# A change to a kernel

A Trainium2 kernel in Tile for eight cores. Each change is traced through the code before it is run; then its result is given, and at the end why.

## The inputs

From the reference program:

~~~python
kernel_name = 'mk_xattn_seq_d2_seqx_r2_06daf4'
~~~

The reference program's inputs, by name, type and shape, before any split over the cores:

~~~text
x: bfloat16 [8, 512, 1024]
ctx_2048: bfloat16 [8, 512, 1024]
L0_xattn_Wq: bfloat16 [64, 512]
L0_xattn_bq: bfloat16 [64]
L0_xattn_Wk: bfloat16 [64, 512]
L0_xattn_bk: bfloat16 [64]
L0_xattn_Wv: bfloat16 [512, 512]
L0_xattn_bv: bfloat16 [512]
L1_xattn_theta_w: bfloat16 [256, 512]
L1_xattn_theta_b: bfloat16 [256]
L1_xattn_phi_w: bfloat16 [256, 512]
L1_xattn_phi_b: bfloat16 [256]
L1_xattn_g_w: bfloat16 [256, 512]
L1_xattn_g_b: bfloat16 [256]
L1_xattn_w_w: bfloat16 [512, 256]
L1_xattn_w_b: bfloat16 [512]
L1_xattn_bn_gamma: bfloat16 [512]
L1_xattn_bn_beta: bfloat16 [512]
L1_xattn_bn_mean: bfloat16 [512]
L1_xattn_bn_var: bfloat16 [512]
~~~

## The kernel

This version passes the check below.

~~~python
from concourse import bass, mybir
from concourse.libnrt import (
    PhysicalAddress,
    get_dma_mask_from_physical,
    logical_to_physical_core_id,
)
from concourse.masks import make_identity
BF = mybir.dt.bfloat16
F32 = mybir.dt.float32
ACT = mybir.ActivationFunctionType
ALU = mybir.AluOpType
AX = mybir.AxisListType
PSUM = bass.MemoryType.PSUM
ET = mybir.EngineType
W = 256
NCH = 1024 // W
NB = 4
NS = 2
def input_shard_spec():
    s = (("core_a", "core_b", "hbm"), None, None)
    return {"x": s, "ctx_2048": s}
class Op:
    def __init__(self, name, engs, deps, emit, slot=None, reads=None, nslot=1, mode="", lat=0.0):
        self.name, self.engs, self.emit, self.slot, self.nslot, self.mode = name, engs, emit, slot, nslot, mode
        self.lat = lat
        self.deps = list(deps)
        self.users = []
        self.readers = []
        self.prio = None
        self.reads = reads
        if reads is not None:
            reads.readers.append(self)
            self.deps.append(reads)
        for d in self.deps:
            if isinstance(d, Op):
                d.users.append(self)
class Plan:
    def __init__(self):
        self.ops = []
        self.by = {}
    def add(self, name, engs, deps, emit, **kw):
        op = Op(name, engs, deps, emit, **kw)
        self.ops.append(op)
        self.by[name] = op
        return op
    @staticmethod
    def pe_scale(t):
        return 1.63 if t < 5.0 else 0.82 if t < 8.4 else 1.0
    def schedule(self, order):
        for i, n in enumerate(order):
            self.by[n].prio = float(i)
        assert all(o.prio is not None for o in self.ops if "PE" in o.engs), [
            o.name for o in self.ops if "PE" in o.engs and o.prio is None
        ]
        def prio(o):
            if o.prio is None:
                o.prio = min([prio(u) for u in o.users], default=1e6) - 0.01
            return o.prio
        for o in self.ops:
            prio(o)
        free = {"PE": 0.6, "DVE": 0.5, "ACT": 3.2, "POOL": 8.0, "SP": 6.2, "NET": 0.0}
        slots = {"b": [[0.0, None] for _ in range(NB)], "s": [[0.0, None] for _ in range(NS)]}
        todo = list(self.ops)
        fin, out = {}, []
        mode = ""
        def ready(o, e):
            t = 0.0
            for d in o.deps:
                if isinstance(d, Op):
                    if d not in fin:
                        return None
                    f, de = fin[d]
                    lat = 0.0 if (de == "PE" and e == "PE") else 0.2 if de == "PE" else 0.13
                    t = max(t, f + lat)
                else:
                    t = max(t, d)
            if o.slot:
                got = []
                for k, (ft, owner) in enumerate(slots[o.slot]):
                    if owner is not None:
                        if any(r not in fin for r in owner.readers):
                            continue
                        ft = max([fin[r][0] + 0.13 for r in owner.readers], default=fin[owner][0])
                    got.append((ft, k))
                if len(got) < o.nslot:
                    return None
                got = sorted(got)[: o.nslot]
                o.cand = [k for _, k in got]
                t = max(t, got[-1][0])
            return t
        while todo:
            best = None
            for e in free:
                rs = [(r, o) for o in todo if e in o.engs for r in (ready(o, e),) if r is not None]
                if not rs:
                    continue
                t0 = max(free[e], min(r for r, _ in rs))
                eps = 0.02 if e == "PE" else 0.08
                r, o = min(((r, o) for r, o in rs if r <= t0 + eps), key=lambda x: x[1].prio)
                st = max(r, free[e])
                if best is None or st < best[0]:
                    best = (st, e, o)
            assert best, [o.name for o in todo]
            st, e, o = best
            dur = o.engs[e]
            if len(o.engs) > 1:
                for e2, d2 in o.engs.items():
                    s2 = max(free[e2], ready(o, e2))
                    if s2 + d2 < st + dur - 1e-9:
                        st, e, dur = s2, e2, d2
            if o.slot:
                ready(o, e)
                for k in o.cand:
                    slots[o.slot][k][1] = o
                o.place = o.cand
            if e == "PE":
                if o.mode != mode:
                    st += 0.11
                mode = o.mode
                dur *= self.pe_scale(st)
            free[e] = st + dur
            fin[o] = (st + dur + o.lat, e)
            todo.remove(o)
            out.append((st, len(out), o, e))
        out.sort(key=lambda x: x[:2])
        return out
def kernel(tc, ins, outs):
    nc = tc.nc
    with (
        tc.tile_pool(name="wp", bufs=1) as wp,
        tc.tile_pool(name="ps", bufs=1, space=PSUM) as ps,
    ):
        with tc.manual_schedule(engines={ET.PE, ET.Activation, ET.DVE, ET.Pool, ET.SP}):
            och, seq = compute(tc, ins, wp, ps)
        gather(tc, wp, och, seq, outs[0])
def compute(tc, ins, wp, ps):
    nc = tc.nc
    pe, act, dve, pool, sp = nc.tensor, nc.scalar, nc.vector, nc.gpsimd, nc.sync
    ENG = {"NET": None, "PE": pe, "ACT": act, "DVE": dve, "POOL": pool, "SP": sp}
    def sb(shape, dt, name):
        return wp.tile(shape, dt, name=name)
    x2a = [sb([128, 4, 256], BF, f"x2_{j}") for j in range(4)]
    x1a, x1b = (sb([128, 4, 512], BF, n) for n in ("x1_01", "x1_23"))
    x2 = [x[:] for x in x2a]
    x1 = [x[:, :, lo : lo + 256] for x in (x1a, x1b) for lo in (0, 256)]
    x2r = ins["ctx_2048"][0].rearrange("(t p) n -> p t n", p=128)
    x1r = ins["x"][0].rearrange("(t p) n -> p t n", p=128)
    wvo = sb([64, 512], BF, "wvo")
    wvc = sb([128, 4, 64], BF, "wvc")
    pgT = sb([128, 4, 512], BF, "pgT")
    thT = sb([128, 4, 256], BF, "thT")
    wqT = sb([128, 4, 64], BF, "wqT")
    wkT = sb([128, 4, 64], BF, "wkT")
    ww = sb([128, 4, 256], BF, "ww")
    pgb = sb([128, 512], BF, "pgb")
    va = sb([32, 128], BF, "va")
    vb = sb([32, 128], BF, "vb")
    warm = sb([128, 128], BF, "warm")
    dve.memset(warm[:], 0.0)
    dve.memset(va[:], 0.0)
    dve.memset(vb[:], 0.0)
    dve.memset(x2a[1][:, 0, 0:64], 0.0)
    at = {"wpa": 3.38, "x2_0": 2.95, "wpb": 4.8, "wk": 6.05, "pbb": 3.75, "x2_1": 4.35, "x2_2": 5.75, "x2_3": 6.85, "wq": 10.1,
          "x1_0": 9.5, "x1_1": 9.5, "wg": 7.75, "pgb": 5.7, "va": 5.8, "wth": 11.1, "vb": 11.1, "wvs": 9.8}
    def load_T(key, dst):
        sp.dma_start_transpose(out=dst, in_=ins[key][:, :])
    def load_b(key, lo):
        pool.dma_start(out=pgb[:, lo : lo + 256], in_=ins[key][:].partition_broadcast(128))
    phi = ins["L1_xattn_phi_w"]
    def load_x2(e, j):
        e.dma_start(out=x2a[j][:], in_=x2r[:, :, j * 256 : (j + 1) * 256])
    load_x2(sp, 0)
    sp.dma_start_transpose(out=pgT[:, :, 0:128], in_=phi[0:128, :])
    load_x2(act, 1)
    sp.dma_start_transpose(out=pgT[:, :, 128:256], in_=phi[128:256, :])
    load_x2(sp, 2)
    load_T("L0_xattn_Wk", wkT[:])
    act.copy(x2a[3][:, 0, 0:8], x2a[0][:, 0, 0:8])
    load_x2(act, 3)
    act.copy(x1a[:, 0, 0:8], pgT[:, 0, 128:136])
    act.dma_start(out=x1a[:], in_=x1r[:, :, 0:512])
    load_T("L1_xattn_g_w", pgT[:, :, 256:512])
    load_T("L0_xattn_Wq", wqT[:])
    load_T("L1_xattn_theta_w", thT[:])
    ident = sb([128, 128], BF, "ident")
    make_identity(nc, ident[:])
    load_b("L1_xattn_phi_b", 0)
    for i, key in enumerate(("L0_xattn_bq", "L0_xattn_bk")):
        pool.dma_start(out=va[i : i + 1, 0:64], in_=ins[key].rearrange("(t p) -> t p", t=1))
    pool.dma_start(out=va[2:6, :], in_=ins["L1_xattn_bn_var"].rearrange("(t p) -> t p", p=128))
    load_b("L1_xattn_g_b", 256)
    rows = [
        ("L0_xattn_bv", 4), ("L1_xattn_theta_b", 2), ("L1_xattn_w_b", 4),
        ("L1_xattn_bn_gamma", 4), ("L1_xattn_bn_beta", 4), ("L1_xattn_bn_mean", 4),
    ]
    r0, vo = 0, {}
    for i, (key, n) in enumerate(rows):
        if i == 2:
            pid = pool.partition_id()
            mine_rows = bass.ds(pid * 64, 64)
            pool.dma_start(out=wvo[:], in_=ins["L0_xattn_Wv"][mine_rows, :])
            pool.dma_start(out=wvc[:], in_=ins["L0_xattn_Wv"].rearrange("(t p) c -> p t c", p=128)[:, :, mine_rows])
        pool.dma_start(out=vb[r0 : r0 + n, :], in_=ins[key].rearrange("(t p) -> t p", p=128))
        vo[key] = r0
        r0 += n
    plan = Plan()
    add = plan.add
    live = {}
    def bank(op, shape, dt):
        ts = [
            ps.tile(shape, dt, name=f"{op.slot}{k}_{op.name}{i}", tag=f"{op.slot}{k}") for i, k in enumerate(op.place)
        ]
        live[op.name] = ts if op.nslot > 1 else ts[0]
        return live[op.name]
    def cp(e, d, s):
        if e is act:
            act.copy(d, s)
        else:
            e.tensor_copy(d, s)
    COPY = {"DVE": 0.6, "ACT": 0.48}
    COPYT = {"DVE": 0.34, "ACT": 0.48}
    def late(n, dst, src, dur, lat=2.2, transpose=False):
        go = sp.dma_start_transpose if transpose else sp.dma_start
        at[n] = add("ld_" + n, {"SP": dur}, [Ke[-1]], lambda e, op: go(out=dst, in_=src), lat=lat)
        at[n].prio = len(at) - 20.0
    def late_loads():
        late("ww", ww[:], ins["L1_xattn_w_w"].rearrange("(t p) c -> p t c", p=128), 0.8)
        late("x1_2", x1b[:], x1r[:, :, 512:1024], 1.6)
        at["x1_3"] = at["x1_2"]
    pre = sb([128, 1], F32, "pre")
    act.activation(pre[:], warm[:, 0:1], ACT.Exp)
    def group(name, deps, dur, shape, dt, mms, slot="b", **kw):
        def emit(e, op):
            p = bank(op, shape, dt)
            mms(p)
        return add(name, {"PE": dur}, deps, emit, slot=slot, **kw)
    def evac(name, g, engs, f, deps=()):
        return add(name, engs, deps, lambda e, op: f(e, live[g.name]), reads=g)
    def warm_up(name, n):
        def mms(p):
            for _ in range(n):
                pe.matmul(p[:], warm[:], warm[:], start=True, stop=True)
        group(name, [], 0.066 * n, [128, 128], F32, mms)
    warm_up("wu0", 27)
    vca = sb([128, 6], F32, "vca")
    inv = sb([128, 4], F32, "inv")
    dup = add("dup", {"DVE": 0.1}, [at["va"]], lambda e, op: dve.tensor_copy(va[0:2, 64:128], va[0:2, 0:64]))
    g = group("veca", [dup], 0.05, [128, 32], BF, lambda p: pe.transpose(p[:], va[:], ident[0:32, 0:32]))
    vcae = evac("vcae", g, {"DVE": 0.1}, lambda e, p: dve.tensor_copy(vca[:], p[:, 0:6]))
    half = sb([128, 4], F32, "half")
    dve.memset(half[:], -0.5)
    def inv_std(e, op):
        pool.tensor_scalar(inv[:], vca[:, 2:6], 1e-5, None, ALU.add)
        pool.tensor_tensor(inv[:], inv[:], half[:], ALU.pow)
    i3 = add("inv", {"POOL": 0.4}, [vcae], inv_std)
    K = sb([128, 512], BF, "K")
    Q = sb([128, 512], BF, "Q")
    Ks = sb([128, 512], BF, "Ks")
    def qk_evac(dst, bi):
        def ev(e, p):
            if e is act:
                act.activation(dst, p[:], ACT.Identity, bias=vca[:, bi : bi + 1])
            else:
                dve.tensor_scalar(dst, p[:], vca[:, bi : bi + 1], None, ALU.add)
        return ev
    QKC = {"DVE": 0.4, "ACT": 0.36}
    Ke, Qe = [], []
    def kmm(ps2):
        for h in range(2):
            for t in range(4):
                for u in range(2):
                    pe.matmul(
                        ps2[h][u * 64 : u * 64 + 64, :], wkT[:, t, :], x2[h + 2 * u][:, t, :], start=t == 0, stop=t == 3
                    )
    g = group("K", [at["x2_3"], at["wk"]], 1.1, [128, 256], F32, kmm, nslot=2, mode="col")
    for h in range(2):
        Ke.append(evac(f"K{h}e", g, QKC,
                       lambda e, p, h=h: qk_evac(K[:, h * 256 : (h + 1) * 256], 1)(e, p[h]), [vcae]))
    def swap(e, op):
        sp.dma_start(out=Ks[64:128, :], in_=K[0:64, :])
        act.dma_start(out=Ks[0:64, :], in_=K[64:128, :])
    Ke.append(add("Ksw", {"SP": 0.6}, list(Ke), swap, lat=0.0))
    Ke[-1].prio = -100.0
    kland = add("Kland", {"NET": 2.0}, [Ke[-1]], lambda e, op: None)
    late_loads()
    vcb = sb([128, 22], F32, "vcb")
    sc = sb([128, 4], F32, "sc")
    cst = sb([128, 4], F32, "cst")
    wws = sb([128, 4, 256], BF, "wws")
    def col(key, i=0, n=1):
        return vcb[:, vo[key] + i : vo[key] + i + n]
    g = group("vecb", [at["vb"]], 0.05, [128, 32], BF, lambda p: pe.transpose(p[:], vb[:], ident[0:32, 0:32]))
    vcbe = evac("vcbe", g, {"DVE": 0.1}, lambda e, p: dve.tensor_copy(vcb[:], p[:, 0:22]))
    bvc = sb([128, 4], BF, "bvc")
    bvce = evac("bvce", g, {"DVE": 0.1}, lambda e, p: dve.tensor_copy(bvc[:], p[:, 0:4]))
    thb = sb([128, 2], F32, "thb")
    def thbv(p):
        for o in range(2):
            for t in range(4):
                pe.matmul(
                    p[:, o : o + 1], thT[:, t, o * 128 : (o + 1) * 128], bvc[:, t : t + 1], start=t == 0, stop=t == 3
                )
    g = group("thbv", [bvce, at["wth"]], 0.4, [128, 2], F32, thbv)
    thbe = evac("thbe", g, {"DVE": 0.1},
                lambda e, p: dve.tensor_add(thb[:], p[:], col("L1_xattn_theta_b", 0, 2)), [vcbe])
    def fold(e, op):
        pool.tensor_mul(sc[:], col("L1_xattn_bn_gamma", 0, 4), inv[:])
        pool.tensor_sub(cst[:], col("L1_xattn_w_b", 0, 4), col("L1_xattn_bn_mean", 0, 4))
        pool.tensor_mul(cst[:], cst[:], sc[:])
        pool.tensor_add(cst[:], cst[:], col("L1_xattn_bn_beta", 0, 4))
        pool.tensor_add(cst[:], cst[:], col("L0_xattn_bv", 0, 4))
        pool.tensor_scalar(sc[:], sc[:], 1.0 / 1024, None, ALU.mult)
        for t in range(4):
            pool.tensor_scalar(wws[:, t, :], ww[:, t, :], sc[:, t : t + 1], 1.0, ALU.mult, ALU.mult)
    fo = add("fold", {"POOL": 2.6}, [vcbe, i3, at["ww"]], fold)
    mine = sb([128, 6, 64], BF, "mine")
    every = sb([128, 8, 6, 64], BF, "every")
    def fmm(p):
        for o in range(2):
            for t in range(4):
                pe.matmul(p[:, o, :], thT[:, t, o * 128 : (o + 1) * 128], wvc[:, t, :], start=t == 0, stop=t == 3)
    g = group("F", [at["wth"], at["wvs"]], 0.35, [128, 2, 64], F32, fmm)
    f1 = evac("Fe", g, {"DVE": 0.25, "ACT": 0.27}, lambda e, p: cp(e, mine[:, 0:2, :], p[:]))
    def wmm(p):
        for t in range(4):
            pe.transpose(p[:, t, :], wvo[:, t * 128 : (t + 1) * 128], ident[0:64, 0:64])
    g = group("wvT", [at["wvs"]], 0.2, [128, 4, 64], BF, wmm)
    f2 = evac("wvTe", g, {"DVE": 0.25, "ACT": 0.27}, lambda e, p: cp(e, mine[:, 2:6, :], p[:]))
    def share(e, op):
        with tc.collective(replica_groups=[list(range(8))], shared_outs=[every[:]], sems=1) as cc:
            (recv,) = cc.sems
            ev, mi = every[:].rearrange("p r a b -> p r (a b)"), mine[:].rearrange("p a b -> p (a b)")
            cc.remote_dma_broadcast_einops(ev, mi, remote_sem=recv, repeat="R p f -> S p R f")
            cc.wait_inc(recv, 16, acquire=[every[:]])
    bc = add("bc", {"POOL": 1.0}, [f1, f2], share)
    land = add("land", {"NET": 2.9}, [bc], lambda e, op: None)
    F = sb([128, 2, 8, 64], BF, "F")
    fc = add("Fc", {"DVE": 0.45}, [land],
             lambda e, op: dve.tensor_copy(F[:], every[:, :, 0:2, :].rearrange("p r u i -> p u r i")))
    wT = sb([128, 4, 2, 128], BF, "wT")
    wTe2 = add("wT", {"SP": 1.15}, [fo, land], lambda e, op: sp.dma_start_transpose(
        out=wT[:].rearrange("p o t c -> p (o t) c"), in_=wws[:].rearrange("p o i -> p (o i)")), lat=2.0)
    for h in range(2):
        def qmm(p, h=h):
            for t in range(4):
                for u in range(2):
                    pe.matmul(
                        p[u * 64 : u * 64 + 64, :], wqT[:, t, :], x1[2 * h + u][:, t, :], start=t == 0, stop=t == 3
                    )
        g = group(f"Q{h}", [at[f"x1_{2 * h}"], at[f"x1_{2 * h + 1}"], at["wq"]], 0.56, [128, 256], F32, qmm, mode="col")
        Qe.append(evac(f"Q{h}e", g, QKC, qk_evac(Q[:, h * 256 : (h + 1) * 256], 0), [vcae]))
    PG = sb([128, 8, 512], BF, "PG")
    def xt(j, t):
        return x2[j // 2][:, t, (j % 2) * 128 : (j % 2) * 128 + 128]
    PGe = []
    for j in range(8):
        halves = (("pa", 0, 128, "wpa"), ("pb", 128, 256, "wpb")) if j < 4 else (("p", 0, 256, "wpb"),)
        for n, lo, hi, w in (*halves, ("g", 256, 512, "wg")):
            def pgmm(p, j=j, lo=lo, hi=hi):
                for t in range(4):
                    pe.matmul(p[:], xt(j, t), pgT[:, t, lo:hi], start=t == 0, stop=t == 3)
            def pge(e, p, j=j, lo=lo, hi=hi):
                dve.tensor_add(PG[:, j, lo:hi], p[:], pgb[:, lo:hi])
            g = group(f"PG{n}{j}", [at[f"x2_{j // 2}"], at[w]], 0.263 * (hi - lo) / 128, [128, hi - lo], F32, pgmm)
            PGe.append(evac(f"PG{n}{j}e", g, {"DVE": 0.06 + 0.29 * (hi - lo) / 256}, pge, [at["pgb" if n == "g" else "pbb"]]))
    PT = sb([128, 8, 1024], BF, "PT")
    PTe = {}
    sgroup = {}
    for pr in range(4):
        def smm(ss, pr=pr):
            for kk in (K, Ks):
                for v in range(2):
                    lo = 64 * v
                    h = v if kk is K else 1 - v
                    pe.matmul(
                        ss[v][:, h * 512 : (h + 1) * 512], Q[lo : lo + 64, pr * 128 : (pr + 1) * 128],
                        kk[lo : lo + 64, :], start=True, stop=True,
                    )
        sgroup[pr] = group(f"S{pr}", [*Ke, kland, Qe[pr // 2]], 0.55, [128, 1024], F32, smm, slot="s", nslot=2, mode="row")
    for i in (0, 2, 1, 3, 4, 6, 5, 7):
        P = sb([128, 1024], BF, f"P{i}")
        nm, sm, rs = (sb([128, 1], F32, f"{n}{i}") for n in ("nm", "sm", "rs"))
        Pn = sb([128, 1024], BF, f"Pn{i}")
        g, v = sgroup[i // 4 * 2 + i % 2], i // 2 % 2
        mx = evac(f"mx{i}", g, {"DVE": 1.14},
                  lambda e, s, nm=nm, v=v: dve.tensor_reduce(nm[:], s[v][:], AX.X, ALU.max, negate=True))
        ex = evac(f"ex{i}", g, {"ACT": 1.1},
                  lambda e, s, P=P, nm=nm, sm=sm, v=v: act.activation(
                      P[:], s[v][:], ACT.Exp, bias=nm[:], accum_out=sm[:]),
                  [mx])
        d = add(f"D{i}", {"DVE": 0.1}, [ex], lambda e, op, rs=rs, sm=sm: dve.reciprocal(rs[:], sm[:]))
        d2 = add(f"N{i}", {"POOL": 1.09, "DVE": 0.42}, [d], lambda e, op, rs=rs, P=P, Pn=Pn: (
            e.tensor_scalar(Pn[:], P[:], rs[:], None, ALU.mult) if e is dve
            else e.tensor_scalar(Pn[:], P[:], rs[:], 1.0, ALU.mult, ALU.mult)))
        PTe[i] = add(f"T{i}", {"SP": 1.15}, [d2, land], lambda e, op, i=i, Pn=Pn: sp.dma_start_transpose(
            out=PT[:, :, i * 128 : (i + 1) * 128], in_=Pn[:]), lat=2.0)
        for op in (mx, ex, d, d2, PTe[i]):
            op.prio = i - 10.0
    MT = sb([128, 2, 256], BF, "MT")
    MTe = []
    for t in range(2):
        def mmm(p, t=t):
            for j in range(8):
                pe.matmul(
                    p[:], PG[:, j, 256 + t * 128 : 256 + (t + 1) * 128], PG[:, j, 0:256], start=j == 0, stop=j == 7
                )
        g = group(f"M{t}", PGe, 1.05, [128, 256], F32, mmm)
        MTe.append(evac(f"M{t}e", g, {"DVE": 0.33, "ACT": 0.27}, lambda e, p, t=t: cp(e, MT[:, t, :], p[:])))
    BT = sb([128, 2, 512], BF, "BT")
    BTe = []
    for t in range(2):
        def bmm(p, t=t):
            for u in range(2):
                pe.matmul(p[:], MT[:, u, t * 128 : (t + 1) * 128], wT[:, :, u, :], start=u == 0, stop=u == 1)
        g = group(f"B{t}", [*MTe, wTe2], 0.53, [128, 512], F32, bmm)
        BTe.append(evac(f"B{t}e", g, COPY, lambda e, p, t=t: cp(e, BT[:, t, :], p[:])))
    ET_ = sb([128, 4, 512], BF, "ET")
    Ee = []
    for t in range(4):
        def emm(p, t=t):
            for u in range(2):
                pe.matmul(p[:], F[:, u, 2 * t : 2 * t + 2, :].rearrange("p r i -> p (r i)"), BT[:, u, :], start=u == 0, stop=u == 1)
        def ee(e, p, t=t):
            dve.tensor_add(
                ET_[:, t, :].rearrange("p (r i) -> p r i", r=8), p[:].rearrange("p (r i) -> p r i", r=8),
                every[:, :, 2 + t, :],
            )
        g = group(f"E{t}", [fc, *BTe], 0.53, [128, 512], F32, emm)
        Ee.append(evac(f"E{t}e", g, {"DVE": 0.61}, ee))
    VT = sb([128, 8, 512], BF, "VT")
    VTe = []
    for c in range(4):
        VTe.append([])
        for h in range(2):
            def vmm(p, c=c, h=h):
                for j in range(4):
                    for t in range(4):
                        pe.matmul(
                            p[:, j, :], xt(4 * h + j, t), ET_[:, t, c * 128 : (c + 1) * 128], start=t == 0, stop=t == 3
                        )
            g = group(f"V{c}{h}", Ee, 1.06, [128, 4, 128], F32, vmm)
            VTe[c].append(evac(f"V{c}{h}e", g, COPY,
                               lambda e, p, c=c, h=h: cp(e, VT[:, 4 * h : 4 * h + 4, c * 128 : (c + 1) * 128], p[:])))
    pieces = {}
    och = [sb([128, 4, W], BF, f"och{k}") for k in range(NCH)]
    for k in range(NCH):
        th = sb([128, 2, W], BF, f"th_{k}")
        the = []
        for o in range(2):
            def thm(p, o=o, k=k):
                for t in range(4):
                    pe.matmul(p[:], thT[:, t, o * 128 : (o + 1) * 128], x1[k][:, t, :], start=t == 0, stop=t == 3)
            def thev(e, p, o=o, th=th):
                if e is act:
                    act.activation(th[:, o, :], p[:], ACT.Identity, bias=thb[:, o : o + 1])
                else:
                    dve.tensor_scalar(th[:, o, :], p[:], thb[:, o : o + 1], None, ALU.add)
            g = group(f"th{k}{o}", [at[f"x1_{k}"], at["wth"]], 0.53, [128, W], F32, thm)
            the.append(evac(f"the{k}{o}", g, {"DVE": 0.4, "ACT": 0.36}, thev, [thbe]))
        for c in range(4):
            halves = ((0, 128), (128, 256)) if k == NCH - 1 else ((0, W),)
            for a, b in halves:
                def om(p, k=k, c=c, th=th, a=a, b=b):
                    for o in range(2):
                        pe.matmul(
                            p[:], BT[:, o, c * 128 : (c + 1) * 128], th[:, o, a:b], start=o == 0, stop=False
                        )
                    for j in range(8):
                        pe.matmul(
                            p[:], VT[:, j, c * 128 : (c + 1) * 128], PT[:, j, k * W + a : k * W + b],
                            start=False, stop=j == 7,
                        )
                def oe(e, p, k=k, c=c, a=a, b=b):
                    dve.scalar_tensor_tensor(
                        out=och[k][:, c, a:b], in0=p[:], scalar=cst[:, c : c + 1], in1=x1[k][:, c, a:b],
                        op0=ALU.add, op1=ALU.add,
                    )
                n = f"{k}{c}" + ("b" if a else "")
                g = group(f"o{n}", [*VTe[c], *the, *BTe, PTe[2 * k], PTe[2 * k + 1]], 1.32 * (b - a) / W,
                          [128, b - a], F32, om)
                evac(f"oe{n}", g, {"DVE": 0.4}, oe, [fo]).prio = 0.0
                pieces[f"oe{n}"] = (k, c, a, b)
    order = (
        "PGp5 wvT PGg3 F V20 o30b PGpa2 PGpa3 E3 B1 PGpa0 V01 E2 E1 PGg1 Q0 o23 E0 M0 o12 o11 V21 PGg2 "
        "S2 V11 PGg4 S0 vecb PGpb2 PGpa1 o13 o30 o33b S1 V10 V30 S3 o02 thbv V31 o33 o21 o10 PGpb3 PGpb0 "
        "PGg0 PGpb1 th01 PGg7 B0 o22 o20 PGp7 K o31 o31b PGg6 V00 PGp6 o00 PGg5 th20 th30 Q1 veca th21 "
        "o32 o32b M1 PGp4 th11 th10 o01 wu0 th00 th31 o03 "
    ).split()
    urgency = (
        "dup=47.5 vcae=48.5 K0e=31.5 K1e=34.5 Ksw=-6.5 Kland=54.5 ld_ww=35.5 ld_x1_2=15.5 vcbe=-3.5 "
        "bvce=74.5 thbe=15.5 fold=4.5 Fe=24.5 wvTe=2.5 bc=38.5 land=76.5 Fc=59.5 wT=56.5 Q0e=4.5 "
        "Q1e=54.5 PGpb0e=66.5 PGg0e=-9.5 PGpa1e=29.5 PGg1e=48.5 PGpa2e=5.5 PGpb2e=47.5 PGg2e=38.5 "
        "PGpa3e=41.5 PGpb3e=66.5 PGg3e=20.5 PGp4e=-9.5 PGg4e=69.5 PGp5e=17.5 PGg5e=36.5 PGg6e=21.5 "
        "PGp7e=-3.5 mx0=69.5 D0=64.5 N0=59.5 T0=9.5 mx2=45.5 D2=5.5 T2=72.5 mx1=37.5 D1=42.5 N1=9.5 "
        "T1=30.5 ex3=15.5 D3=60.5 N3=76.5 T3=76.5 mx4=58.5 ex4=4.5 D4=33.5 N4=65.5 T4=63.5 mx6=62.5 "
        "D6=6.5 N6=41.5 mx5=35.5 ex5=3.5 N5=26.5 T5=-8.5 mx7=54.5 D7=57.5 M0e=59.5 M1e=-6.5 B0e=10.5 "
        "B1e=6.5 E0e=19.5 E2e=16.5 E3e=33.5 V00e=43.5 V10e=63.5 V20e=20.5 V21e=9.5 V30e=50.5 V31e=14.5 "
        "the00=34.5 the01=15.5 the11=54.5 the20=9.5 the21=19.5 the30=39.5 the31=36.5 "
    ).split()
    for item in urgency:
        n, v = item.split("=")
        plan.by[n].prio = float(v)
    seq = []
    for st, _, op, e in plan.schedule(order):
        op.emit(ENG[e], op)
        if op.name in pieces:
            seq.append(pieces[op.name])
    return och, seq
def gather(tc, wp, och, sends, out):
    nc = tc.nc
    bufs = {(k, c): wp.tile([128, 7, W], BF, name=f"in{k}{c}") for k in range(NCH) for c in range(4)}
    waits = [(sends[a:b], 1, 8) for a, b in zip(range(12), range(1, 13))]
    for i in range(12, 20, 2):
        parts = ((1, 8),) if i < 16 else ((1, 4), (4, 8)) if i < 18 else ((1, 4), (4, 6), (6, 8))
        waits += [(sends[i : i + 2], lo, hi) for lo, hi in parts]
    with tc.collective(
        replica_groups=[list(range(8))], shared_outs=[b[:] for b in bufs.values()], sems=len(waits)
    ) as cc:
        for arm in tc.SwitchCoreId([ET.Pool, ET.SP], n=512):
            rank = arm.logical % 8
            base = arm.logical - rank
            me = int(arm) % 128
            phys = [logical_to_physical_core_id(base + r, arm.node_id_4, trn_type="TRN2") for r in range(8)]
            masks = [get_dma_mask_from_physical(p, phys[0]) for p in phys]
            cnt = [bin(m).count("1") for m in masks]
            if rank:
                assert phys[rank] == me
                dst = PhysicalAddress.from_phys(phys[0], node_id=arm.node_id_4)
                for s in sends:
                    k, c, a, b = s
                    (sem,) = [i for i, (ss, lo, hi) in enumerate(waits) if s in ss and lo <= rank < hi]
                    cc.remote_dma(
                        bufs[k, c][:, rank - 1, a:b], och[k][:, c, a:b],
                        remote_sem=cc.sems[sem], pid=dst.pnc, routing_id=dst.rid, dma_engine_mask=masks[rank],
                    )
            else:
                cc.wait_entry_barrier(synchronizes=[])
                def view(lo, hi, k, c):
                    return out[lo:hi, c * 128 : (c + 1) * 128, k * W : (k + 1) * W].rearrange("r p n -> p r n")
                mine = [(k, c) for k, c, a, b in sends if b == W]
                done = 0
                for i, (ss, lo, hi) in enumerate(waits):
                    last = max(mine.index((k, c)) for k, c, a, b in ss)
                    while done < min(len(mine), last + 1 + (i < 10)):
                        k, c = mine[done]
                        nc.sync.dma_start(out=view(0, 1, k, c)[:, 0, :], in_=och[k][:, c, :])
                        done += 1
                    cc.wait_inc(
                        cc.sems[i], len(ss) * sum(cnt[lo:hi]),
                        acquire=[bufs[k, c][:, lo - 1 : hi - 1, a:b] for k, c, a, b in ss],
                    )
                    for k, c, a, b in ss:
                        if b == W:
                            nc.sync.dma_start(out=view(lo, hi, k, c), in_=bufs[k, c][:, lo - 1 : hi - 1, :])
~~~

## The check

Each version is built for the chip and then run in the instruction-level simulator with its race detector on. The run must end, and the outputs must be finite and agree with the reference within bounds. A version can fail by a data race, a semaphore race, a deadlock, NaN or inf, wrong values, a read of memory that it has not written, or a refusal by the build. The simulator fills memory that was never written with NaN and refuses most reads of bytes that still belong to an earlier tile. Tile gives a tile its slot at its first write; tiles of one tag take their slots in the order in which the code first writes them, while other ready work may be reordered; a deadlock over slots is found when the kernel is built. The race detector takes semaphore waits and drains, with what follows from them, as order. Queue order serves between TensorE's matmuls and transposes, except in the row-tile case below; on another engine it does not order a compute instruction's write after an earlier compute instruction's read, whatever the distance. It also counts as data races, when nothing orders them, two engines on one PSUM bank and 32-partition quadrant, reads included; two matmuls from different row tiles of one tiling mode into one bank and quadrant; and two Pool instructions in which different Q7 cores both read or both write the same 16 partitions, the cores being counted from each operand's start partition. A wait on an engine's compute instruction covers its earlier compute instructions. Most reads of SBUF or PSUM bytes last written under another tensor's name are refused, padding included.

## Change 1, to the kernel above

~~~diff
--- before.py
+++ after.py
@@ -481,21 +481,20 @@
                 evac(f"oe{n}", g, {"DVE": 0.4}, oe, [fo]).prio = 0.0
                 pieces[f"oe{n}"] = (k, c, a, b)
     order = (
-        "PGp5 wvT PGg3 F V20 o30b PGpa2 PGpa3 E3 B1 PGpa0 V01 E2 E1 PGg1 Q0 o23 E0 M0 o12 o11 V21 PGg2 "
-        "S2 V11 PGg4 S0 vecb PGpb2 PGpa1 o13 o30 o33b S1 V10 V30 S3 o02 thbv V31 o33 o21 o10 PGpb3 PGpb0 "
-        "PGg0 PGpb1 th01 PGg7 B0 o22 o20 PGp7 K o31 o31b PGg6 V00 PGp6 o00 PGg5 th20 th30 Q1 veca th21 "
-        "o32 o32b M1 PGp4 th11 th10 o01 wu0 th00 th31 o03 "
+        "PGpb0 PGg6 E3 S0 o30 V01 E2 PGpb3 PGg2 o00 Q0 S2 PGpa2 th30 o10 o01 V31 PGpb1 vecb o22 o30b o02 "
+        "M0 M1 PGpb2 o21 o23 wu0 wvT PGp7 V11 veca B1 o33b PGg3 B0 PGpa3 PGg7 K thbv PGpa1 V10 th01 F "
+        "o33 V30 o20 V20 S3 PGp6 PGg4 PGg1 E0 PGg5 PGg0 Q1 V21 o13 PGp4 o31b E1 o12 th00 V00 o31 o32b "
+        "o32 S1 th21 th11 o11 PGpa0 PGp5 th10 th20 th31 o03 "
     ).split()
     urgency = (
-        "dup=47.5 vcae=48.5 K0e=31.5 K1e=34.5 Ksw=-6.5 Kland=54.5 ld_ww=35.5 ld_x1_2=15.5 vcbe=-3.5 "
-        "bvce=74.5 thbe=15.5 fold=4.5 Fe=24.5 wvTe=2.5 bc=38.5 land=76.5 Fc=59.5 wT=56.5 Q0e=4.5 "
-        "Q1e=54.5 PGpb0e=66.5 PGg0e=-9.5 PGpa1e=29.5 PGg1e=48.5 PGpa2e=5.5 PGpb2e=47.5 PGg2e=38.5 "
-        "PGpa3e=41.5 PGpb3e=66.5 PGg3e=20.5 PGp4e=-9.5 PGg4e=69.5 PGp5e=17.5 PGg5e=36.5 PGg6e=21.5 "
-        "PGp7e=-3.5 mx0=69.5 D0=64.5 N0=59.5 T0=9.5 mx2=45.5 D2=5.5 T2=72.5 mx1=37.5 D1=42.5 N1=9.5 "
-        "T1=30.5 ex3=15.5 D3=60.5 N3=76.5 T3=76.5 mx4=58.5 ex4=4.5 D4=33.5 N4=65.5 T4=63.5 mx6=62.5 "
-        "D6=6.5 N6=41.5 mx5=35.5 ex5=3.5 N5=26.5 T5=-8.5 mx7=54.5 D7=57.5 M0e=59.5 M1e=-6.5 B0e=10.5 "
-        "B1e=6.5 E0e=19.5 E2e=16.5 E3e=33.5 V00e=43.5 V10e=63.5 V20e=20.5 V21e=9.5 V30e=50.5 V31e=14.5 "
-        "the00=34.5 the01=15.5 the11=54.5 the20=9.5 the21=19.5 the30=39.5 the31=36.5 "
+        "dup=44.5 vcae=4.5 inv=30.5 K0e=65.5 Ksw=61.5 Kland=45.5 ld_ww=35.5 ld_x1_2=12.5 vcbe=61.5 "
+        "bvce=32.5 thbe=12.5 fold=0.5 Fe=24.5 wvTe=37.5 land=62.5 wT=11.5 Q0e=18.5 Q1e=64.5 PGg0e=7.5 "
+        "PGpa1e=-0.5 PGpa2e=71.5 PGpb2e=46.5 PGg2e=6.5 PGpa3e=25.5 PGp4e=5.5 PGg4e=40.5 PGg5e=47.5 "
+        "PGg7e=51.5 mx0=60.5 ex0=2.5 N0=58.5 T0=54.5 ex2=76.5 N2=43.5 mx1=1.5 D1=72.5 T1=44.5 ex3=45.5 "
+        "D3=0.5 T3=76.5 mx4=32.5 ex4=18.5 N4=38.5 mx6=62.5 D6=45.5 N6=64.5 T6=12.5 ex5=40.5 D5=-2.5 "
+        "N5=-9.5 T5=-7.5 mx7=63.5 ex7=40.5 D7=49.5 N7=42.5 T7=21.5 M0e=34.5 M1e=37.5 B0e=65.5 B1e=8.5 "
+        "E0e=6.5 E1e=31.5 E2e=1.5 E3e=45.5 V00e=17.5 V11e=50.5 V21e=-4.5 V31e=61.5 the00=38.5 the01=36.5 "
+        "the10=69.5 the20=9.5 the21=67.5 the30=48.5 "
     ).split()
     for item in urgency:
         n, v = item.split("=")
~~~

### Trace

1. Hunks. There is one hunk.
 - `order` is replaced: it is the same list of PE group names with new ranks, which are the priorities of PE groups in `schedule`.
 - `urgency` is replaced: new priorities for evacuations, softmax steps, loads and transposes; names missing from it keep their defaults.
 - No shape, tag, bank count or semaphore increment changes. What can change is the emission order, the engine picked for an op that lists two, the bank picked in `op.place`, and `seq`, which `gather` receives as `sends`.

2. Names. `schedule` asserts that every PE op has a priority. The new list still names the eight S, Q, K, M, B groups with F, wvT, veca, vecb, thbv and wu0, E0-3, V00-V31, th00-th31, twelve `oXY` with k<3 and the eight halves of k=3. Every PG group appears (pa0-3, pb0-3, p4-p7, g0-g7). The assertion holds.

3. Data order in `compute`. Can a new priority emit a reader before its writer? `ready` returns None until every dep is in `fin`, and the output is sorted by start time and then by `len(out)`. A consumer starts no earlier than its producer's finish, so emission stays topological. A slot is reused only after `any(r not in fin for r in owner.readers)` is false. Banks and tags are therefore first written after the previous owner's readers. Closed.

4. What `gather` assumes about `seq`. There are 20 pieces: 12 with k<3, each (0,256), and for k=3 four pairs (0,128),(128,256).
 - `waits` has singles for indices 0..11, then pairs (12,13), (14,15), (16,17), (18,19).
 - On rank 0, after a wait, `if b == W:` stores `bufs[k, c][:, lo - 1 : hi - 1, :]`, the whole 256 columns.
 - The acquire covers only `a:b` of the pieces in that wait.
 - So for k=3 the first half must lie in an earlier wait or in the same pair as the second half.

5. Ranks of the k=3 pieces. Old: o30b 5, o30 about 27, then o33b, o33, o31, o31b, o32, o32b. The old order also puts two b halves ahead of their partners, so it relies on those couples landing in one pair at index 12 or later. New: o30 4, o30b 20, o33b 33, o33 44, o31b 59, o31 64, o32b 65, o32 66. Three b halves now precede their partners. Both halves of one c have the same deps, so within a couple rank decides. The question is whether the six pieces of c=3, 1, 2 still fall in the last pairs.

6. When does k=3 become ready? It needs `PTe[6]` and `PTe[7]`. From `sgroup[i // 4 * 2 + i % 2]`, i=6 uses S2 and i=7 uses S3. k=0 needs i=0 (S0) and i=1 (S1); k=1 needs i=2 (S0) and i=3 (S1). New ranks: S0 3, S2 11, S3 48, S1 67. Only one S group fits at a time, because `nslot=2` and NS=2.

7. PE by hand.
 - wu0 runs 0.6 to 3.5; PGpa1 and pa0 to about 4.36; pa2, pa3 to 5.2; pb0, pb3, pb1, pb2 to 6.1; veca, p4 and p5 to about 7.0; p7 to 7.45; K to about 8.5.
 - K evacuations end about 9.1 and Ksw about 9.7. `ld_x1_2` takes 1.6 plus latency 2.2, so x1_2 is in at about 13.6. Kland is about 11.75.
 - Q0 runs near 10.2, and S0 starts near 11.9 and ends near 12.6.
 - Two DVE maxima of 1.14 and two ACT exps of 1.1 follow, mixed with PG evacuations, so the S slots free at about 16.5 or later.

8. Which S is second? Q1 (55) can run from 13.7, behind the remaining PG groups, which last until about 16. Around 16.5 the ready set holds Q1 (55), th00 (62) and S1 (67), with M0/M1 (22, 23) once PG is evacuated. All of those rank ahead of S1, and after Q1e S2 (11) does too. M0 and M1 take 2.1 us, longer than Q1's evacuation. S2 is therefore very likely second. When the slots free again, S3 (48) and S1 (67) are both ready on inputs, so S3 goes first. Estimated order: S0, S2, S3, S1.

9. Consequence. T6 and T7 come from S2 and S3, with priorities 12.5 and 21.5; T1 and T3 come from S1, with 44.5 and 76.5. So k=3 and k=2 become ready no later than k=0 and k=1. Even if all 20 pieces became ready together, rank gives o30, o00, o10, o01, o22, o02, o30b, o21, o23, o33b, o33, and so on. o33b has index 9, a single wait, and o33 index 10. If k=3 is ready earlier than k=0, o33b is earlier still. Also o11 (70) and o03 (76) fall behind all the k=3 pieces.

10. Follow o33b. It is sent as (3,3,128,256) with its own semaphore. Rank 0 waits `len(ss) * sum(cnt[1:8])` and acquires `bufs[3, 3][:, 0:7, 128:256]`. Since b == W it issues `nc.sync.dma_start(out=view(1, 8, 3, 3), in_=bufs[3, 3][:, 0:7, :])`, which reads columns 0..127 too. Those are written by the peers' remote DMAs for o33, whose semaphore is waited on in a later entry. Nothing orders that remote write against this read. Could order on the peers' queues serve, with o33 first? It is sent after o33b, and the Trainium skill's DMA page says two DMAs through one engine are not ordered and that the completion semaphore is the ordering available.

11. Rank 0's own rows. `done` stores `och[k][:, c, :]`, and all of `och` is emitted in `compute` before `gather`, so local dependencies cover both halves. Closed. The wait counts stay consistent, since each rank looks up the same `waits` list; no semaphore race or deadlock follows from the reorder.

12. Weighing. The build should accept the code, and compute-side order stays sound. The forecast fault is at the receive buffers: a store of a whole (3,c) block after waiting for only its second half, while remote writes of the first half are still unordered. It would show as a data race on `bufs`; the same bytes could also be unwritten NaN at that moment, which ranks next. The remaining doubt is the hand schedule: a pass would need S1 to slip ahead and the k=3 couples to align in the last pairs.

Verdict before the run: it fails with a data race (chance of passing: 14 in 100).

### Result

The version failed with a data race.

~~~text
concourse.bass_interp.WorkerRaceCondition: Worker process crashed during simulation: 1 (exit code 1)
Worker 1 raised bass_rust.RaceCondition: Multi-core race on in33_1030: prior op issued by core 3, current op issued by core 0 (detected on core 0)
READ(in33_1030) without proper synchronization with prior op WRITE(in33_1030) that updates collective_4_88 to 16, but this READ only waited on collective_4_88 >= 0. The current op is SDMA packets on HWDGE queue of SP (qSPDynamicHW) engines 0,1,2,3,4,5,6,7,8,9,10,11,12,13,14,15 (#26 on engine 0).
Prior Instruction I-1215 :  PL RemoteDMAHostgenTriggerAnt wait:S[DVE_88]>=62 out=[dt.bfloat16@in33_1030_set+512:[[1792, 128], [1, 128]]] in=[dt.bfloat16@och3_224_set+768:[[1024, 128], [1, 128]]] local_sem_update=SyncUpdate(sync_type='semaphore', id=142, ant_name='DMAHOSTGEN2_88', update_mode='sem-add-imm', update_value=16, update_reg=None) dma_engine_masks=[65535] alu_ops=[0] n_srcs=[1] n_dsts=[1] dst_core_ids=[4] dst_routing_ids=[0] dst_write_sems=[105] dst_write_sem_names=['collective_4_88'] src_core_ids=[256] src_read_sems=[256] src_read_sem_names=['']  layer=timed_kernel
Current Instruction I-1124 :  SP DMACopy wait:S[DMAHW6_88]>=48 out=[dt.bfloat16@out_set+918272:[[1024, 128], [524288, 7], [1, 256]]] in=[dt.bfloat16@in33_1030_set:[[1792, 128], [256, 7], [1, 256]]] queue=qSPDynamicHW mode=Copy oob_is_err=True cce_op=AluOpType.bypass single_packet=False ant_dge_precooked=True  update:S[DMAHW6_88]+=16 layer=timed_kernel
Prior Instruction Traceback:
File "kernel.py", line 135, in kernel
gather(tc, wp, och, seq, outs[0])
File "kernel.py", line 531, in gather
cc.remote_dma(
~~~

## Trying a fix

Step 10 found it: on `in33_1030`, core 3's write at +512 is slot 2, columns 0 to 127; core 0's `DMACopy` reads all 256 columns with `collective_4_88` at 0. The store must follow whichever half is later in `sends`; this mends every k=3 couple.

~~~diff
--- before.py
+++ after.py
@@ -550,4 +550,4 @@
                     )
                     for k, c, a, b in ss:
-                        if b == W:
+                        if (k, c) not in [q[:2] for q in sends[sends.index((k, c, a, b)) + 1 :]]:
                             nc.sync.dma_start(out=view(lo, hi, k, c), in_=bufs[k, c][:, lo - 1 : hi - 1, :])
~~~

Each block is now stored at its last piece in `sends`, after the `wait_inc` calls of both halves, so both counts cover the read. Entries never become coarser in ranks, so `lo:hi` of the later piece is covered by earlier waits and every rank is stored once. Counts, semaphores and the new order stay. The risks are a second fault of the new compute order, hidden by this race, and a read resting on two separate acquires; both seem small. Chance of passing: 88 in 100.

The patched version passed the check.

The pass confirms that a whole-block store placed after both halves' waits clears the reported race, with the new order kept. It cures the fault and adds no more order than the 256-column read needs. It gives up only the earlier, unsafe store. The single hunk was tested in the schedule this version produces, not in other orders, and the patched version was not run on a chip. The code shows no further place to mend.

## Why change 1 failed

By default `cc.wait_inc` executes nothing: it holds back this core's later reads and writes of what `acquire=` names, here only columns `a:b`. The test `b == W` took the second half for the last to be waited for. Before the change that rested on the position of the halves in `seq`, since no line of `gather` enforced it.

On a chip harm is possible too: the store can send unreceived columns to the output, and o33's own entry has b of 128, so in the failing version nothing stores them again.

The trace in hindsight. The forecast was right, and for the reported cause. Step 10 decided it.

False details:
- Step 2, "eight S, Q, K, M, B groups": 4+2+1+2+2 = 11.
- Step 5, "o30 about 27": 31 in the old list.
- Step 7, "pa2, pa3 to 5.2; pb0": pa2 ends near 4.79, and pb0, ready at 4.8 with rank 0, goes before pa3.
- Step 9, "o22, o02, o30b": o30b (20) precedes o02 (21); the index 9 for o33b and 10 for o33 still hold under that step's assumption.

Steps 7 to 9 are hand-simulated estimates. The results settle that o33b's store came without o33's count, and that the patched version passes with the new `order` and `urgency` unchanged. They settle neither the S order nor the indices.

To carry over. When a change only reorders priorities but the emission order feeds positional grouping such as `waits`, check that every store reads only bytes acquired in that or an earlier entry, here both halves of each k=3 block.
